# A change to a kernel

A Trainium2 kernel in raw Bass. Each change is traced through the code before it is run; then its result is given, and at the end why.

## The inputs

From the reference program:

~~~python
kernel_name = 'mk_adj_resnorm_d4_adj_r2_622e81'
~~~

The reference program's inputs, by name, type and shape:

~~~text
x: float32 [2048, 256]
adj: float32 [2048, 2048]
L0_gnn_W_stack: float32 [2, 256, 512]
L1_gnn_W: float32 [256, 256]
L2_gnn_W_neigh: float32 [256, 256]
L2_gnn_b_neigh: float32 [256]
L2_gnn_W_self: float32 [256, 256]
L2_gnn_b_self: float32 [256]
L3_gnn_W1: float32 [256, 128]
L3_gnn_b1: float32 [128]
L3_gnn_W2: float32 [128, 256]
L3_gnn_b2: float32 [256]
~~~

## The kernel

This version passes the check below. Parts that the changes do not touch are left out, as marked.

~~~python
from contextlib import ExitStack
import concourse.bass as bass
from concourse import mybir
F32 = mybir.dt.float32
F32R = mybir.dt.float32r
I32 = mybir.dt.int32
ALU = mybir.AluOpType
ACT = mybir.ActivationFunctionType
AX = mybir.AxisListType
P = 128
LO_BITS = 0xFFF
LN_EPS = 1e-5
DEG_EPS = 1e-5
SLOPE = 0.01
def before(b, u, n=1):
    for _ in range(n):
        b, u = (b, 0) if u else (b - 2, 1)
    return b, u
# ... lines 19 to 22 left out
        self.sem, self.base = sem, base
def ge(eng, signal, count):
    if isinstance(count, int) and count <= 0:
        return
    if isinstance(signal, Signal):
        eng.wait_ge(signal.sem, count + signal.base)
    else:
        eng.wait_ge(signal, count)
def alone(eng, passed):
    eng.sem_inc(passed, 1)
def adjacency_resnet(nc, x, adj, w_gat, w_gcn, w_neigh, b_neigh, w_self, b_self, w1, b1, w2, b2, out):
    N, D = x.shape
    NT = N // P
    KT = D // P
    CH = 512
    NCH = N // CH
# ... lines 39 to 46 left out
    xs_dram = nc.dram_tensor("features_scratch", (N, D), F32, kind="Internal").ap()
    rs_dram = nc.dram_tensor("self_term_scratch", (N, D), F32, kind="Internal").ap()
    xs_rows = xs_dram.rearrange("(t p) d -> t p d", p=P)
    rs_rows = rs_dram.rearrange("(t p) d -> t p d", p=P)
    ctx = ExitStack()
    with ctx:
        def sem(name):
            return ctx.enter_context(nc.semaphore(name))
        def sb(name, shape, dt=F32, scope=ctx):
            return scope.enter_context(nc.sbuf_tensor(name, shape, dt))
        keep = sb("keep", [P, NT, D])
        w2h = sb("w2h", [P, KT, 2 * D], F32R)
        w2l = sb("w2l", [P, KT, 2 * D], F32R)
        w3ah = sb("w3ah", [P, KT, HID], F32R)
        w3al = sb("w3al", [P, KT, HID], F32R)
        w3bh = sb("w3bh", [P, D], F32R)
        w3bl = sb("w3bl", [P, D], F32R)
        ident = sb("ident", [P, P])
        identr = sb("identr", [P, P], F32R)
        stat = [sb(f"stationary{u}", [P, N], F32R) for u in range(2)]
        ringh = [stat[0][:, c * CH:(c + 1) * CH] for c in range(NCH)]
        ringl = [stat[1][:, c * CH:(c + 1) * CH] for c in range(NCH)]
        xt_h = [sb(f"xt_h{u}", [P, KT, P], F32R) for u in range(2)]
        xt_l = [sb(f"xt_l{u}", [P, KT, P], F32R) for u in range(2)]
        xs = [sb(f"xs{u}", [P, D]) for u in range(2)]
# ... lines 72 to 77 stand in the diff
        rdeg = sb("rdeg", [P, NT])
        norms = sb("norm_values", [P, 2, 8])
        stats = [norms[:, u, 0:6] for u in range(2)]
        mvt = [norms[:, u, 6:8] for u in range(2)]
# ... lines 82 to 88 stand in the diff
        eps, one = const[:, 0:1], const[:, 1:2]
        row = sb("row_values", [P, 2, 2 * NCH + 3])
        mx = [row[:, u, 0:NCH] for u in range(2)]
        rs = [row[:, u, NCH:2 * NCH] for u in range(2)]
        nmax = [row[:, u, 2 * NCH:2 * NCH + 1] for u in range(2)]
        rsum = [row[:, u, 2 * NCH + 1:2 * NCH + 2] for u in range(2)]
        rinv = [row[:, u, 2 * NCH + 2:2 * NCH + 3] for u in range(2)]
        dsq = sb("dsq", [P, NT])
        gat = ExitStack()
        xtall_h = sb("xtall_h", [P, KT, N], F32R, gat)
        xtall_l = sb("xtall_l", [P, KT, N], F32R, gat)
        wst_h = sb("wst_h", [P, KT, N], F32R, gat)
        wst_l = sb("wst_l", [P, KT, N], F32R, gat)
        val = sb("val", [P, NT, 2 * D], F32R, gat)
        wht = sb("wht", [P, KT, N], F32, gat)
        prob = [sb(f"prob{u}", [P, N], F32, gat) for u in range(2)]
        arow = [sb(f"arow{u}", [P, N], F32, gat) for u in range(2)]
        whs_h = [sb(f"whs_h{u}", [P, KT, P], F32R, gat) for u in range(2)]
# ... lines 107 to 111 left out
        wn_raw = arow[0][:, 0:KT * D].rearrange("p (k n) -> p k n", k=KT)
        ws_raw = arow[0][:, KT * D:2 * KT * D].rearrange("p (k n) -> p k n", k=KT)
        w1_raw = arow[0][:, 2 * KT * D:3 * KT * D].rearrange("p (k n) -> p k n", k=KT)
        w3a_raw = arow[0][:, 3 * KT * D:3 * KT * D + KT * HID].rearrange("p (k n) -> p k n", k=KT)
        w3b_raw = arow[0][:, 3 * KT * D + KT * HID:3 * KT * D + KT * HID + D]
        bs_raw = arow[1][:, 0:D]
        gat.close()
        pm = sb("pm", [P, NT, 2 * D], F32R)
        adjt = sb("adjt", [P, NT, N])
        nat = [adjt[:, NT - 1, c * CH:(c + 1) * CH] for c in range(NCH)]
# ... lines 122 to 129 left out
        scores = ctx.enter_context(nc.psum_tensor("scores", [P, N], F32))
        tb = [ctx.enter_context(nc.psum_tensor(f"tb{i}", [P, CH], F32)) for i in range(2)]
        ob0 = ctx.enter_context(nc.psum_tensor("ob0", [P, CH], F32))
        xb0 = ctx.enter_context(nc.psum_tensor("xb0", [P, CH], F32))
        ob = [ob0, scores[:, 0:CH]]
        xb = [xb0, scores[:, CH:2 * CH]]
        jb = [scores[:, 2 * CH:3 * CH], scores[:, 3 * CH:4 * CH]]
        passed = {e: sem(f"waits_passed_{e}") for e in ("sync", "gpsimd", "scalar", "vector")}
# ... lines 138 to 162 left out
        class Gat:
            def __init__(self, l):
                def s(name, total):
                    return counter(f"gat_{name}", total)
                self.prod = s("projection_done", 4 * NCH + 1)
                self.staged = s("wht_staged", KT * NCH + 1)
                self.kept = s("wht_kept", NCH + 1)
                self.wsh = s("wst_hi", KT * NCH)
                self.wsl = s("wst_lo", KT * NCH + 1)
                self.vt = s("values_transposed", 2 * NCH)
                self.vh = s("values_hi", 2 * NCH)
                self.vl = s("values_lo", 2 * NCH + 1)
                self.adj = [s(f"adjacency_loaded_{u}", 8 * NT) for u in range(2)]
                self.xres = [s(f"residual_loaded_{u}", 8 * NT * (l == LAYERS - 1)) for u in range(2)]
                self.qh = s("query_hi", NT)
                self.q = s("query_ready", NT)
                self.sc = s("scores_ready", 4 * NT)
                self.mx = s("chunk_max", 4 * NT)
# ... lines 181 to 188 stand in the diff
                self.av = s("values_summed", 4 * NT)
                self.rsum = s("row_sum", NT)
                self.rinv = s("row_sum_inverse", NT)
                self.tmp = s("lo_half_scaled", NT)
                self.z = s("attention_scaled", NT)
                self.zx = s("residual_added", NT)
                self.new = s("rows_ready", NT)
                self.rows = s("rows_kept", NT)
                self.stat = s("statistics", NT * (l == LAYERS - 1))
                self.aggr = s("tile_mean_variance", NT * (l == LAYERS - 1))
                self.mv = s("mean_variance", NT * (l == LAYERS - 1))
                self.xtr = s("rows_transposed", NT * (l < LAYERS - 1))
                self.xth = s("rows_transposed_hi", NT * (l < LAYERS - 1))
# ... lines 202 to 207 stand in the diff
        s_dsq = sem("degree_root")
        s_dinv = sem("degree_inverses")
# ... lines 210 to 216 stand in the diff
        n_prj = sem("block1_projection")
        n_ph = sem("norm0_moving_hi")
        n_pl = sem("norm0_moving_lo")
        class Agg:
            def __init__(self, name, width, proj, norm, load_self, last):
                def s(what, total):
                    return counter(f"agg_{what}", total)
                c = name == "block1"
                self.name, self.w, self.proj, self.norm = name, width, proj, norm
                self.load_self, self.last = load_self, last
                self.nat = [s(f"adjacency_chunk{p}_loaded", 16 * NT * c) for p in range(NCH)]
                self.xres = [s(f"residual_loaded_{u}", 8 * NT * norm) for u in range(2)]
                self.rin = [s(f"self_term_loaded_{u}", 8 * NT * load_self) for u in range(2)]
                self.tr = s("adjacency_transposed", 4 * NT * c)
                self.kept = s("adjacency_kept", 4 * NT * c)
                self.front = s("front_half_ready", NT)
                self.back = s("back_half_ready", NT)
                self.ah = s("adjacency_hi", 4 * NT)
# ... lines 235 to 241 left out
                self.mv = s("mean_variance", NT * norm)
                self.sd = s("deviation", NT * norm)
                self.rstd = s("deviation_inverse", NT * norm)
                self.new = s("rows_ready", NT)
# ... lines 246 to 255 left out
        C = Agg("block1", D, (w2h, w2l, KT, 2 * D), True, False, False)
# ... lines 257 to 261 left out
        def middle(eng, a, slot):
            last = (NT - AHEAD) // 2 if a is C else NT // 2 - 1
# ... lines 264 to 266 left out
            if a is C:
# ... lines 268 to 272 left out
        def _(sp):
            per_k = "(k p) n -> p k n"
            for g in range(NCH):
                sp.dma_start(keep[:, g * TPC:(g + 1) * TPC, :], x_all[:, g * TPC:(g + 1) * TPC, :]).then_inc(s_x[g], 16)
# ... lines 277 to 285 left out
            for l, g in enumerate(G):
                if l:
                    ge(sp, G[l - 1].tr, 4 * (NT - 1))
                    sp.dma_start(wg_raw, w_gat[l].rearrange(per_k, p=P)).then_inc(s_wgraw[l], 16)
                def load(b, u):
                    t = b + u
                    ge(sp, g.msk, 4 * t - 4)
                    if not isinstance(t, int):
                        alone(sp, passed["sync"])
                    ge(sp, g.deg, t - 1)
                    if not isinstance(t, int):
                        alone(sp, passed["sync"])
                    sp.dma_start(arow[u][:, :], adj_rows[t]).then_inc(g.adj[u].sem, 16)
                    if l == LAYERS - 1:
                        ge(sp, g.rows, t - 1)
                        sp.dma_start(xres[u][:, :], x_rows[t]).then_inc(g.xres[u].sem, 16)
                if l == 0:
                    sp.wait_ge(s_wl, 3)
                    sp.wait_ge(s_w2t, 2)
                    sp.wait_ge(s_bsum, 1)
                else:
                    ge(sp, G[l - 1].msk, 4 * NT)
                    ge(sp, G[l - 1].deg, NT)
                load(0, 0)
                load(0, 1)
                with sp.Fori(1, NT // 2) as half:
                    b = 2 * half
                    load(b, 0)
                    load(b, 1)
# ... lines 315 to 332 stand in the diff
                    ge(sp, prev.rout, 16 * NT)
                if k == 0:
                    sp.wait_ge(n_prj, NT)
                    sp.dma_start(bout[:, :], b2[None, :].to_broadcast([P, D])).then_inc(s_bt, 16)
                    sp.dma_start(bhid[:, :], b1[None, :].to_broadcast([P, HID])).then_inc(s_bt, 16)
                def load_res(b, u):
                    t = b + u
                    if a.norm:
                        ge(sp, a.y, t - 1)
                        sp.dma_start(xres[u][:, :], xs_rows[t]).then_inc(a.xres[u].sem, 16)
                    if a.load_self:
                        sp.dma_start(rin[u][:, :], rs_rows[t]).then_inc(a.rin[u].sem, 16)
                def store(b, u):
                    t = b + u
                    if a.norm:
# ... lines 348 to 353 stand in the diff
                if k and a.norm:
                    src = aggs[k - 1] if aggs[k - 1].norm else aggs[k - 2]
                    for u in range(2):
                        ge(sp, src.out[u], 8 * NT)
                def slot(b, u, nat=True, fin=True):
# ... lines 359 to 367 stand in the diff
                with sp.Fori(1, last) as half:
                    slot(2 * half, 0)
                    slot(2 * half, 1)
                if a is C:
                    slot(2 * last, 0)
                    slot(2 * last, 1, nat=False)
                    with sp.Fori(last + 1, NT // 2) as half:
# ... lines 375 to 381 stand in the diff
        @block.gpsimd
        def _(pool):
            nc.gpsimd.memset(ident[:, :], 0.0).then_inc(s_id, 1)
            pool.wait_ge(s_id, 1)
            nc.gpsimd.affine_select(out=ident[:, :], in_=ident[:, :], compare_op=ALU.not_equal, fill=1.0, base=0,
                                    pattern=[[-1, P]], channel_multiplier=1).then_inc(s_id, 1)
            nc.gpsimd.memset(eps[:, :], LN_EPS).then_inc(s_cst, 1)
            nc.gpsimd.memset(one[:, :], 1.0).then_inc(s_cst, 1)
            pool.wait_ge(s_bias, 32)
            nc.gpsimd.tensor_tensor(bsum[:, :], bsum[:, :], bs_raw, ALU.add).then_inc(s_bsum, 1)
            for l, g in enumerate(G):
                def query(b, u):
                    t = b + u
                    ge(pool, g.sc, 4 * t - 4)
                    if not isinstance(t, int):
                        alone(pool, passed["gpsimd"])
                    src = wht[:, :, bass.ts(t, P)]
                    nc.gpsimd.tensor_copy(whs_h[u][:, :, :], src).then_inc(g.qh.sem, 1)
                    ge(pool, g.qh, t + 1)
                    alone(pool, passed["gpsimd"])
                    nc.gpsimd.tensor_tensor(whs_l[u][:, :, :], src, whs_h[u][:, :, :].bitcast(F32),
                                            ALU.subtract).then_inc(g.q.sem, 1)
                def mask(b, u):
                    t = b + u
                    ge(pool, g.adj[u], 8 * b + 16)
                    for c in range(NCH):
                        ge(pool, g.ex, 4 * t + c + 1)
                        cs = slice(c * CH, (c + 1) * CH)
                        nc.gpsimd.tensor_tensor(prob[u][:, cs], prob[u][:, cs], arow[u][:, cs],
                                                ALU.mult).then_inc(g.msk.sem, 1)
                def residual(b, u):
                    t = b + u
                    ge(pool, g.z, t + 1)
                    alone(pool, passed["gpsimd"])
                    nc.gpsimd.tensor_tensor(zb[u][:, :], zb[u][:, :], keep[:, t, :], ALU.add).then_inc(g.zx.sem, 1)
                def keep_rows(b, u):
                    if l < LAYERS - 1:
                        ge(pool, g.new, b + u + 1)
                        alone(pool, passed["gpsimd"])
                        nc.gpsimd.tensor_copy(keep[:, b + u, :], xs[u][:, :]).then_inc(g.rows.sem, 1)
                def slot(b, u, main=True, nxt=True, av=True, fin=True):
                    if fin:
                        keep_rows(*before(b, u, 2))
# ... lines 425 to 428 left out
                    if av:
                        residual(*before(b, u))
# ... lines 431 to 442 left out
            def term(a, b, u):
                t = b + u
                ge(pool, a.r, t + 1)
                if a is Dg:
                    ge(pool, a.rin[u], 8 * b + 16)
                    nc.gpsimd.tensor_tensor(zb[u][:, :], zb[u][:, :], rin[u][:, :], ALU.add).then_inc(a.rb.sem, 1)
                elif a is E:
                    nc.gpsimd.tensor_tensor(zb[u][:, 0:HID], zb[u][:, 0:HID], bhid[:, :], ALU.add).then_inc(a.rb.sem, 1)
                else:
                    nc.gpsimd.tensor_tensor(zb[u][:, :], zb[u][:, :], bout[:, :], ALU.add).then_inc(a.rb.sem, 1)
# ... lines 453 to 459 left out
        def _(act):
# ... lines 461 to 475 left out
            for l, g in enumerate(G):
                if l:
                    act.wait_ge(s_wgraw[l], 16)
                    ge(act, G[l - 1].prod, 4 * NCH + 1)
                    copy(wg_h[:, :, :], wg_raw).then_inc(s_wgh[l], 1)
                act.sem_inc(g.kept.sem, 1)
                with act.Fori(0, NCH) as i:
# ... lines 483 to 486 left out
                    for o in range(KT):
                        ge(act, g.prod, 4 * i + KT + o + 2)
                        alone(act, passed["scalar"])
                        copy(wst_h[:, o, bass.ts(i, CH)], scores[:, (KT + o) * CH:(KT + o + 1) * CH])\
                            .then_inc(g.wsh.sem, 1)
                    for h in range(2):
                        ge(act, g.vt, 2 * i + h + 1)
                        alone(act, passed["scalar"])
                        copy(val[:, bass.ds(i * TPC + 2 * h, 2), 0:D],
# ... lines 496 to 516 left out
                def rows_hi(b, u):
                    if l < LAYERS - 1:
                        t = b + u
                        ge(act, g.xtr, t + 1)
                        alone(act, passed["scalar"])
                        copy(xtall_h[:, :, bass.ts(t, P)],
                             xb0[:, 0:D].rearrange("p (k i) -> p k i", k=KT)).then_inc(g.xth.sem, 1)
                def slot(b, u, main=True, av=True, fin=True):
                    p = before(b, u)
# ... lines 526 to 528 left out
                    if fin:
                        rows_hi(*before(b, u, 2))
# ... lines 531 to 553 left out
            def n_deviation(first, last):
                ge(act, G[-1].mv, last)
                nc.scalar.activation(sd[:, first:last], mv[:, first:last, 1], ACT.Sqrt, bias=eps[:, :])\
                    .then_inc(s_sd0, 1)
            def n_hi(t, u):
                act.wait_ge(n_xtr, t + 1)
                ge(act, n_prj, t - 1)
                copy(xt_h[u][:, :, :], xb[u][:, 0:D].rearrange("p (k i) -> p k i", k=KT)).then_inc(n_xth, 1)
            def n_moving(t, u):
                act.wait_ge(n_prj, t + 1)
                if not isinstance(t, int):
                    alone(act, passed["scalar"])
                copy(pm[:, t, 0:D], jb[u][:, 0:D], scale=dinv[:, bass.ds(t, 1)]).then_inc(n_ph, 1)
            def keep_adj(t, c):
                ge(act, C.tr, 4 * t + c + 1)
                if not isinstance(t, int):
                    alone(act, passed["scalar"])
# ... lines 571 to 574 left out
            ge(act, G[0].deg, NT)
            nc.scalar.activation(dsq[:, :], deg[:, :], ACT.Sqrt, bias=one[:, :]).then_inc(s_dsq, 1)
# ... lines 577 to 601 left out
            def parts(k, a):
                w, prev = a.w, aggs[k - 1] if k else None
                def split(q):
# ... lines 605 to 607 left out
                    copy(pm[:, js, 0:w], keep[:, js, 0:w]).then_inc(a.ph.sem, 1)
                def rows_hi(b, u):
                    t = b + u
                    if a.proj:
# ... lines 612 to 614 left out
                        copy(xt_h[u][:, 0:kt, :], xb[u][:, 0:kt * P].rearrange("p (k i) -> p k i", k=kt))\
                            .then_inc(a.xth.sem, 1)
                def lo_half(b, u):
# ... lines 618 to 620 left out
                    alone(act, passed["scalar"])
                    kw = {}
                    if a is C:
                        kw = {"scale": dinv[:, bass.ds(t, 1)]}
                    elif a is Dg:
                        kw = {"scale": rdeg[:, bass.ds(t, 1)]}
                    copy(tmp[:, 0:w], ob[u][:, w:2 * w], **kw).then_inc(a.tmp.sem, 1)
                def deviation(b, u):
                    t = b + u
                    if a.norm:
                        ge(act, a.mv, t + 1)
                        nc.scalar.activation(sd[:, u:u + 1], mv[:, u, 1:2], ACT.Sqrt, bias=eps[:, :])\
                            .then_inc(a.sd.sem, 1)
                def keep_proj(b, u):
                    t = b + u
                    if a.proj:
                        width = min(D, a.proj[3])
                        ge(act, a.prj, t + 1)
                        alone(act, passed["scalar"])
                        copy(keep[:, t, 0:width], jb[u][:, 0:width]).then_inc(a.pk.sem, 1)
                return split, rows_hi, lo_half, deviation, keep_proj
            def general():
                for k, a in enumerate(aggs):
                    split, rows_hi, lo_half, deviation, keep_proj = parts(k, a)
                    def hi(t, c):
                        n = 4 * t + c
                        if a is C:
                            ge(act, a.kept, n + 1)
                        ge(act, a.mm, n - 3)
                        alone(act, passed["scalar"])
                        copy(ringh[c], adjt[:, t, c * CH:(c + 1) * CH]).then_inc(a.ah.sem, 1)
                    def slot(b, u, main=True, nxt=True, ep=True, fin=True, fresh=True):
                        t = b + u
                        p, pp = before(b, u), before(b, u, 2)
                        fresh = fresh and a is C
# ... lines 656 to 693 left out
            def exact():
                def front(k, b, u):
# ... lines 696 to 698 left out
                    if a is C:
                        ge(act, a.kept, 4 * t + 2)
                    ge(act, a.mm, 4 * t - 6)
                    alone(act, passed["scalar"])
                    copy(stat[u][:, 0:N // 2], adjt[:, t, 0:N // 2]).then_inc(a.front.sem, 1)
                for k, a in enumerate(aggs):
                    _, rows_hi, lo_half, deviation, keep_proj = parts(k, a)
                    def slot(b, u, nxt=True, ep=True, fin=True, fresh=True):
                        p, pp, n = before(b, u), before(b, u, 2), after(b, u)
# ... lines 708 to 711 left out
                        if nxt and a is not C:
                            front(k, *n)
                        if a is C and fresh:
# ... lines 715 to 717 left out
                        if a is C and fresh:
# ... lines 719 to 721 left out
                        if a is C and fresh:
                            keep_adj(b + u + AHEAD, 2)
                        if a is C and nxt:
                            front(k, *n)
                        if a is C and fresh:
# ... lines 727 to 754 left out
            low = act.value_load(anylow[0:1, 0:1])
            with act.If(low > 0):
# ... lines 757 to 760 left out
        def _(dve):
            dve.wait_ge(s_id, 2)
            nc.vector.tensor_copy(identr[:, :], ident[:, :]).then_inc(s_idr, 1)
# ... lines 764 to 779 left out
            for l, g in enumerate(G):
# ... lines 781 to 783 left out
                with dve.Fori(0, NCH) as i:
                    ge(dve, g.staged, KT * i + KT + 1)
                    nc.vector.tensor_copy(wht[:, :, bass.ts(i, CH)], wht_g[:, :, :]).then_inc(g.kept.sem, 1)
                    for o in range(KT):
                        ge(dve, g.wsh, KT * i + o + 1)
                        rest(wst_l[:, o, bass.ts(i, CH)], scores[:, (KT + o) * CH:(KT + o + 1) * CH],
                             wst_h[:, o, bass.ts(i, CH)]).then_inc(g.wsl.sem, 1)
                    for h in range(2):
                        ge(dve, g.vh, 2 * i + h + 1)
                        two = bass.ds(i * TPC + 2 * h, 2)
                        rest(val[:, two, D:2 * D], tb[h][:, :].rearrange("p (a d) -> p a d", a=2),
                             val[:, two, 0:D]).then_inc(g.vl.sem, 1)
                def chunk_max(b, u, c):
# ... lines 797 to 800 left out
                    nc.vector.reduce_max(mx[u][:, c:c + 1], scores[:, c * CH:(c + 1) * CH], AX.X)\
                        .then_inc(g.mx.sem, 1)
                def row_max(b, u):
# ... lines 804 to 806 left out
                    nc.vector.reduce_max(nmax[u][:, :], mx[u][:, :], AX.X, negate=True).then_inc(g.nmax.sem, 1)
# ... lines 808 to 812 left out
                def row_sum(b, u):
                    t = b + u
                    ge(dve, g.ex, 4 * t + 4)
                    nc.vector.reduce_sum(rsum[u][:, :], rs[u][:, :], AX.X).then_inc(g.rsum.sem, 1)
# ... lines 817 to 819 left out
                def degree(b, u):
                    if l == 0:
                        t = b + u
                        ge(dve, g.adj[u], 8 * b + 16)
                        nc.vector.reduce_sum(deg[:, bass.ds(t, 1)], arow[u][:, :], AX.X).then_inc(g.deg.sem, 1)
                def low_bits(b, u):
                    if l == 1:
                        t = b + u
                        ge(dve, g.msk, 4 * t + 4)
                        raw = arow[u][:, :].bitcast(I32)
                        nc.vector.tensor_scalar(raw, raw, LO_BITS, None, ALU.bitwise_and).then_inc(g.low.sem, 1)
                        ge(dve, g.low, t + 1)
                        nc.vector.tensor_reduce(bits[:, bass.ds(t, 1)], raw, AX.X, ALU.max).then_inc(g.deg.sem, 1)
                def scaled(b, u):
# ... lines 834 to 836 left out
                    ge(dve, g.new, t - 1)
                    nc.vector.scalar_tensor_tensor(zb[u][:, :], ob0[:, 0:D], rinv[u][:, :], tmp[:, :],
                                                   ALU.mult, ALU.add).then_inc(g.z.sem, 1)
                def finish(b, u):
                    t = b + u
                    ge(dve, g.zx, t + 1)
                    if l == LAYERS - 1:
                        nc.vector.scalar_tensor_tensor(keep[:, t, :], zb[u][:, :], SLOPE, zb[u][:, :],
                                                       ALU.mult, ALU.max).then_inc(g.new.sem, 1)
# ... lines 846 to 848 left out
                    nc.vector.scalar_tensor_tensor(xs[u][:, :], zb[u][:, :], SLOPE, zb[u][:, :],
                                                   ALU.mult, ALU.max).then_inc(g.new.sem, 1)
                def finish2(b, u):
                    t = b + u
                    ge(dve, g.new, t + 1)
                    ge(dve, g.xres[u], 8 * b + 16)
                    nc.vector.tensor_tensor(keep[:, t, :], keep[:, t, :], xres[u][:, :], ALU.add)\
                        .then_inc(g.rows.sem, 1)
                def finish3(b, u):
# ... lines 858 to 860 left out
                    alone(dve, passed["vector"])
                    nc.vector.bn_stats(stats[u][:, :], keep[:, t, :]).then_inc(g.stat.sem, 1)
                def finish4(b, u):
                    t = b + u
                    ge(dve, g.stat, t + 1)
                    ge(dve, g.mv, t - 1)
                    alone(dve, passed["vector"])
                    nc.vector.bn_aggr(mvt[u][:, :], stats[u][:, :]).then_inc(g.aggr.sem, 1)
                def finish5(b, u):
                    t = b + u
                    ge(dve, g.aggr, t + 1)
                    nc.vector.tensor_copy(mv[:, t, :], mvt[u][:, :]).then_inc(g.mv.sem, 1)
                def rows_lo(b, u):
                    if l < LAYERS - 1:
                        t = b + u
                        ge(dve, g.xth, t + 1)
                        cols = bass.ts(t, P)
                        rest(xtall_l[:, :, cols], xb0[:, 0:D].rearrange("p (k i) -> p k i", k=KT),
                             xtall_h[:, :, cols]).then_inc(g.xtl.sem, 1)
                def slot(b, u, main=True, av=True, fin=True):
                    p, pp = before(b, u), before(b, u, 2)
# ... lines 882 to 911 left out
                        row_sum(*p)
                    if main:
                        degree(b, u)
                    if av:
                        low_bits(*p)
                        scaled(*p)
                slot(0, 0, av=False, fin=False)
                slot(0, 1, fin=False)
                slot(2, 0)
                slot(2, 1)
                with dve.Fori(2, NT // 2) as half:
                    b = 2 * half
                    slot(b, 0)
                    slot(b, 1)
                if l < LAYERS - 1:
                    slot(NT, 0, main=False)
                    slot(NT, 1, main=False, av=False)
# ... lines 929 to 940 stand in the diff
                ge(dve, n_prj, t - 1)
                rest(xt_l[u][:, :, :], xb[u][:, 0:D].rearrange("p (k i) -> p k i", k=KT), xt_h[u][:, :, :])\
                    .then_inc(n_xtl, 1)
            def n_moving(t, u):
                dve.wait_ge(n_ph, t + 1)
                nc.vector.scalar_tensor_tensor(pm[:, t, D:2 * D], jb[u][:, 0:D], dinv[:, bass.ds(t, 1)],
                                               pm[:, t, 0:D].bitcast(F32), ALU.mult, ALU.subtract)\
                    .then_inc(n_pl, 1)
            lo(NT - 2, 1, 0)
            nc.vector.tensor_scalar(rdeg[:, :], deg[:, :], DEG_EPS, None, ALU.add).then_inc(s_dpl, 1)
            lo(NT - 2, 1, 1)
            finish(NT - 2, 0)
            dve.wait_ge(s_dpl, 1)
            nc.vector.reciprocal(rdeg[:, :], rdeg[:, :]).then_inc(s_dinv, 1)
            dve.wait_ge(s_dsq, 1)
            nc.vector.reciprocal(dinv[:, :], dsq[:, :]).then_inc(s_dinv, 1)
            finish2(NT - 2, 0)
            row_sum(NT - 2, 1)
            lo(NT - 2, 1, 2)
            n_inverse(0, NT - 2, 1)
            finish3(NT - 2, 0)
            ge(dve, G[0].rows, NT)
            ge(dve, G[0].xtr, NT)
            n_rows(0, 0)
            lo(NT - 2, 1, 3)
            n_rows(1, 1)
            finish4(NT - 2, 0)
            n_lo(0, 0)
# ... lines 969 to 996 stand in the diff
            n_lo(NT - 1, 1)
            n_moving(NT - 2, 0)
            dve.wait_ge(s_any, 1)
            nc.vector.tensor_copy(anylow[:, :], ob[1][0:1, 0:1]).then_inc(s_flag, 1)
            n_moving(NT - 1, 1)
            def parts(k, a):
                w, prev = a.w, aggs[k - 1] if k else None
                def split(q):
                    js = slice(q * TPC, (q + 1) * TPC)
                    ge(dve, a.ph, q + 1)
                    rest(pm[:, js, w:2 * w], keep[:, js, 0:w], pm[:, js, 0:w]).then_inc(a.pl.sem, 1)
                def rows_lo(b, u):
                    t = b + u
                    if a.proj:
                        kt = a.proj[2]
                        ge(dve, a.xth, t + 1)
                        ge(dve, a.prj, t - 1)
                        rest(xt_l[u][:, 0:kt, :], xb[u][:, 0:kt * P].rearrange("p (k i) -> p k i", k=kt),
                             xt_h[u][:, 0:kt, :]).then_inc(a.xtl.sem, 1)
                def total(b, u):
                    t = b + u
                    ge(dve, a.tmp, t + 1)
                    dst, o = zb[u][:, 0:w], ob[u][:, 0:w]
                    if a in (C, Dg):
                        d = dinv if a is C else rdeg
                        nc.vector.scalar_tensor_tensor(dst, o, d[:, bass.ds(t, 1)], tmp[:, 0:w],
                                                       ALU.mult, ALU.add).then_inc(a.r.sem, 1)
                    else:
                        nc.vector.tensor_tensor(dst, o, tmp[:, 0:w], ALU.add).then_inc(a.r.sem, 1)
# ... lines 1026 to 1033 stand in the diff
                            ge(dve, prev.xtr, NT)
                def residual(b, u):
                    t = b + u
                    if a is C:
                        ge(dve, a.r, t + 1)
                    else:
                        ge(dve, a.rb, t + 1)
                    if not a.norm:
                        rows_free(b, u)
                        ge(dve, a.xtr, t - 1)
                        nc.vector.tensor_scalar(xs[u][:, 0:w], zb[u][:, 0:w], 0.0, None, ALU.max)\
                            .then_inc(a.new.sem, 1)
                        return
                    ge(dve, a.xres[u], 8 * b + 16)
                    if a.last:
                        nc.vector.tensor_tensor(zb[u][:, :], zb[u][:, :], xres[u][:, :], ALU.add).then_inc(a.y.sem, 1)
                    else:
                        nc.vector.scalar_tensor_tensor(zb[u][:, :], zb[u][:, :], 0.0, xres[u][:, :],
                                                       ALU.max, ALU.add).then_inc(a.y.sem, 1)
                    ge(dve, a.y, t + 1)
                    nc.vector.bn_stats(stats[u][:, :], zb[u][:, :]).then_inc(a.stat.sem, 1)
                    ge(dve, a.stat, t + 1)
                    ge(dve, a.sd, t - 1)
                    alone(dve, passed["vector"])
                    nc.vector.bn_aggr(mv[:, u, :], stats[u][:, :]).then_inc(a.mv.sem, 1)
                def norm(b, u):
# ... lines 1060 to 1063 left out
                    nc.vector.reciprocal(rstd[:, u:u + 1], sd[:, u:u + 1]).then_inc(a.rstd.sem, 1)
                    ge(dve, a.rstd, t + 1)
# ... lines 1066 to 1069 left out
                    nc.vector.tensor_scalar(xs[u][:, :], zb[u][:, :], mv[:, u, 0:1], rstd[:, u:u + 1],
                                            ALU.subtract, ALU.mult).then_inc(a.new.sem, 1)
                def self_term(b, u):
                    t = b + u
                    if a is C:
# ... lines 1075 to 1080 left out
            def general():
                for k, a in enumerate(aggs):
# ... lines 1083 to 1088 left out
                    def slot(b, u, main=True, nxt=True, ep=True, fin=True, fresh=True):
                        t = b + u
                        p, pp = before(b, u), before(b, u, 2)
# ... lines 1092 to 1122 left out
            def exact():
                def back(k, b, u):
# ... lines 1125 to 1127 left out
                    if a is C:
                        ge(dve, a.kept, 4 * t + 4)
                    ge(dve, a.mm, 4 * t - 4)
                    nc.vector.tensor_copy(stat[u][:, N // 2:N], adjt[:, t, N // 2:N]).then_inc(a.back.sem, 1)
                for k, a in enumerate(aggs):
                    _, rows_lo, total, residual, norm, self_term = parts(k, a)
                    def slot(b, u, nxt=True, ep=True, fin=True, fresh=True):
                        p, pp, n = before(b, u), before(b, u, 2), after(b, u)
# ... lines 1136 to 1139 left out
                        if nxt and a is not C:
# ... lines 1141 to 1146 left out
                        if nxt and a is C:
# ... lines 1148 to 1177 left out
            low = dve.value_load(anylow[0:1, 0:1])
            with dve.If(low > 0):
# ... lines 1180 to 1183 left out
        def _(pe):
# ... lines 1185 to 1192 left out
            for g in range(NCH):
                pe.wait_ge(s_x[g], 16)
                for k in range(KT):
                    ge(pe, s_x0l, KT * (g - 1) + k + 1)
                    for a in range(TPC):
                        last = nc.tensor.transpose(tb[k][:, a * P:(a + 1) * P],
                                                   keep[:, g * TPC + a, k * P:(k + 1) * P], ident[:, :])
                    last.then_inc(s_x0t, 1)
            pe.wait_ge(s_wraw, 5 * 16)
            for k in range(KT):
                pe.wait_ge(s_x0l, KT * (NCH - 1) + k + 1)
                for i, raw in enumerate((wn_raw, ws_raw)):
                    for o in range(KT):
                        at = i * D + o * P
                        last = nc.tensor.transpose(tb[k][:, at:at + P], raw[:, o, k * P:(k + 1) * P], ident[:, :])
                last.then_inc(s_w2t, 1)
            pe.wait_ge(s_w2l, KT)
            for l, g in enumerate(G):
                pe.wait_ge(s_wgl[l], 1)
                if l:
                    ge(pe, G[l - 1].xtl, NT)
                    ge(pe, G[l - 1].ex, 4 * NT)
# ... lines 1215 to 1218 left out
                with pe.Fori(0, NCH) as i:
                    gs = bass.ts(i, CH)
# ... lines 1221 to 1231 left out
                    for h in range(2):
                        for a in range(2):
                            for k in range(KT):
                                at = a * D + k * P
                                last = nc.tensor.transpose(tb[h][:, at:at + P],
                                                           wht_g[:, k, (2 * h + a) * P:(2 * h + a + 1) * P],
                                                           ident[:, :])
# ... lines 1239 to 1249 left out
                def turn(b, u, c):
                    n = 4 * (b + u) + c
                    ge(pe, g.msk, n + 1)
                    ge(pe, g.al, n - 1)
                    for q in range(TPC):
                        j = c * TPC + q
                        last = nc.tensor.transpose(tb[c % 2][:, q * P:(q + 1) * P], prob[u][:, j * P:(j + 1) * P],
                                                   ident[:, :])
# ... lines 1258 to 1269 left out
                def rows(b, u):
                    if l < LAYERS - 1:
                        t = b + u
                        ge(pe, g.new, t + 1)
                        ge(pe, g.xtl, t)
                        for k in range(KT):
                            last = nc.tensor.transpose(xb0[:, k * P:(k + 1) * P], xs[u][:, k * P:(k + 1) * P],
                                                       ident[:, :])
                        last.then_inc(g.xtr.sem, 1)
                def slot(b, u, main=True, av=True, fin=True):
                    p = before(b, u)
# ... lines 1281 to 1288 left out
                    if fin:
                        rows(*before(b, u, 2))
                    if main:
                        score(b, u, NCH - 1)
                    if av:
                        attend(*p, 0)
                        turn(*p, 2)
                        attend(*p, 1)
                        turn(*p, 3)
                        attend(*p, 2)
                        attend(*p, 3)
                slot(0, 0, av=False, fin=False)
                slot(0, 1, fin=False)
                slot(2, 0)
                slot(2, 1)
                with pe.Fori(2, NT // 2) as half:
                    b = 2 * half
                    slot(b, 0)
                    slot(b, 1)
# ... lines 1308 to 1320 stand in the diff
                ge(pe, n_pl, t - 1)
                exact3(jb[u][:, 0:D], [(xt_h[u][:, k, :], xt_l[u][:, k, :], w1h[:, k, :], w1l[:, k, :])
                                       for k in range(KT)]).then_inc(n_prj, 1)
            def turn_adj(t, c):
                n = 4 * t + c
                ge(pe, C.nat[c], 16 * t + 16)
                ge(pe, C.kept, n - 1)
                if isinstance(n, int) and n < 2:
                    ge(pe, G[-1].al, 4 * NT)
                for q in range(TPC):
                    last = nc.tensor.transpose(tb[c % 2][:, q * P:(q + 1) * P], nat[c][:, q * P:(q + 1) * P],
                                               ident[:, :])
                last.then_inc(C.tr.sem, 1)
            turn(NT - 2, 1, 0)
            turn(NT - 2, 1, 1)
            attend(NT - 2, 1, 0)
            turn(NT - 2, 1, 2)
            attend(NT - 2, 1, 1)
            turn(NT - 2, 1, 3)
            attend(NT - 2, 1, 2)
            n_rows(0, 0)
            attend(NT - 2, 1, 3)
            turn_adj(0, 0)
# ... lines 1344 to 1357 stand in the diff
                for c in range(NCH):
                    n_step(q, c)
            n_step(AHEAD - 1, 0)
            n_step(AHEAD - 1, 1)
            pe.wait_ge(s_bits, 1)
            pe.wait_ge(s_cst, 2)
            mm(ob[1][0:1, 0:1], lowbits[:, :], one[:, :], True, True).then_inc(s_any, 1)
            n_step(AHEAD - 1, 2)
            n_step(AHEAD - 1, 3)
            n_proj(NT - 1, 1)
            pe.wait_ge(s_idr, 1)
            def parts(k, a):
                prev = aggs[k - 1] if k else None
                def begin(b, u, c):
                    t = b + u
                    if not k and isinstance(t, int) and t < 2:
                        ge(pe, n_pl, TPC * (c + 1))
# ... lines 1375 to 1381 left out
                def rows(b, u):
                    t = b + u
                    if a.proj:
                        ge(pe, a.new, t + 1)
# ... lines 1386 to 1388 left out
                        for h in range(a.proj[2]):
                            hs = slice(h * P, (h + 1) * P)
                            last = nc.tensor.transpose(xb[u][:, hs], xs[u][:, hs], ident[:, :])
                        last.then_inc(a.xtr.sem, 1)
                def project(b, u):
                    t = b + u
                    if a.proj:
# ... lines 1396 to 1399 left out
                        if k and isinstance(t, int) and t < 2 and prev.proj:
                            ge(pe, prev.pk, NT)
                            if prev is C:
                                ge(pe, prev.rt, NT)
                        ge(pe, a.pk, t - 1)
                        if a is C:
# ... lines 1406 to 1409 left out
            def general():
                for k, a in enumerate(aggs):
                    begin, rows, project = parts(k, a)
                    w = a.w
                    def main_sum(b, u, c):
# ... lines 1415 to 1417 left out
                        for q in range(TPC):
# ... lines 1419 to 1422 left out
                            last = mm(ob[u][:, 0:w], ringl[c][:, qs], pm[:, j, 0:w], False, end and a is not C)
                        if c == NCH - 1 and a is C:
                            last = mm(ob[u][:, 0:2 * w], identr[:, :], pm[:, t, :], False, True)
                        last.then_inc(a.mm.sem, 1)
                    def slot(b, u, main=True, ep=True, fin=True, fresh=True):
                        for c in range(NCH):
                            if main:
                                main_sum(b, u, c)
                            if a is C and fresh:
                                turn_adj(b + u + AHEAD, c)
                            if c == 1 and fin:
                                project(*before(b, u, 2))
                        if ep:
                            rows(*before(b, u))
# ... lines 1437 to 1445 left out
            def exact():
                def main_sum(k, b, u, c, signals=1):
# ... lines 1448 to 1454 left out
                    for q in range(TPC):
                        j = c * TPC + q
                        last = mm(ob[u][:, 0:2 * w], stat[u][:, j * P:(j + 1) * P], pm[:, j, 0:2 * w], j == 0,
                                  j == NT - 1 and a is not C)
                        if TPC - signals <= q < TPC - 1:
                            last.then_inc(a.mm.sem, 1)
                    if c == NCH - 1 and a is C:
# ... lines 1462 to 1464 left out
                for k, a in enumerate(aggs):
                    _, rows, project = parts(k, a)
                    def slot(b, u, ep=True, fin=True, fresh=True):
                        for c in range(NCH):
                            main_sum(k, b, u, c)
                            if a is C and fresh:
                                turn_adj(b + u + AHEAD, c)
                            if c == 1 and fin:
                                project(*before(b, u, 2))
                        if ep:
                            rows(*before(b, u))
# ... lines 1476 to 1497 left out
            low = pe.value_load(anylow[0:1, 0:1])
            with pe.If(low > 0):
# ... lines 1500 to 1520 left out
~~~

## The check

Each version is built for the chip and then run in the instruction-level simulator with its race detector on. The run must end, and the outputs must be finite and agree with the reference within bounds. A version can fail by a data race, a semaphore race, a deadlock, NaN or inf, wrong values, a read of memory that it has not written, or a refusal by the build. The simulator fills memory that was never written with NaN and refuses most reads of bytes that still belong to an earlier tile.

## Change 1, to the kernel above

~~~diff
--- before.py
+++ after.py
@@ -72,6 +72,7 @@
         tmp = sb("tmp", [P, D])
         zb = [sb(f"zb{u}", [P, D]) for u in range(2)]
         xres = [sb(f"xres{u}", [P, D]) for u in range(2)]
+        nrow = xs + zb
         bsum = sb("bsum", [P, D])
         deg = sb("deg", [P, NT])
         dinv = sb("dinv", [P, NT])
@@ -82,7 +83,7 @@
         mv = sb("mv", [P, NT, 2])
         sd = sb("sd", [P, NT])
         rstd = sb("rstd", [P, NT])
-        bits = sb("bits", [P, NT])
+        bits = sb("bits", [P, NT - 1 + 2 * NCH])
         lowbits = sb("lowbits", [P, 1])
         anylow = sb("anylow", [1, 1], I32)
         const = sb("constants", [P, 2])
@@ -181,8 +182,8 @@
                 self.nmax = s("row_max", NT)
                 self.ex = s("exp_done", 4 * NT)
                 self.msk = s("masked", 4 * NT)
-                self.low = s("low_bits_masked", NT * (l == 1))
-                self.deg = s("degree_or_low_bits", NT)
+                self.low = s("low_bits_masked", (NT - 1) * (l == 1))
+                self.deg = s("degree_or_low_bits", NT - (l == 1))
                 self.tr = s("probs_transposed", 4 * NT)
                 self.ah = s("probs_hi", 4 * NT)
                 self.al = s("probs_lo", 4 * NT)
@@ -202,6 +203,7 @@
                 self.xtl = s("rows_transposed_lo", NT * (l < LAYERS - 1))
         G = [Gat(l) for l in range(LAYERS)]
         s_bits = sem("low_bits_ready")
+        s_last = sem("last_low_bits")
         s_any = sem("low_bits_summed")
         s_flag = sem("low_bits_flag_ready")
         s_dpl = sem("degree_plus_eps")
@@ -210,7 +212,7 @@
         s_sd0 = sem("norm0_deviation")
         s_rstd0 = sem("norm0_inverse")
         n_new = sem("norm0_rows")
-        n_out = [sem(f"norm0_rows_stored_{u}") for u in range(2)]
+        n_out = [sem(f"norm0_rows_stored_{c}") for c in range(NCH)]
         n_xtr = sem("norm0_transposed")
         n_xth = sem("norm0_hi")
         n_xtl = sem("norm0_lo")
@@ -315,18 +317,18 @@
             def load_nat(t, c):
                 ge(sp, C.tr, 4 * t + c - 3)
                 sp.dma_start(nat[c], adj_rows[t][:, c * CH:(c + 1) * CH]).then_inc(C.nat[c].sem, 16)
-            def store0(t, u):
+            def store0(t, c):
                 sp.wait_ge(n_new, t + 1)
-                sp.dma_start(xs_rows[t], xs[u][:, :]).then_inc(n_out[u], 16)
+                sp.dma_start(xs_rows[t], nrow[c][:, :]).then_inc(n_out[c], 16)
             ge(sp, G[-1].prod, 4 * NCH + 1)
             for c in range(NCH):
                 load_nat(0, c)
             with sp.Fori(0, NT // NCH) as q:
                 for c in range(NCH):
-                    store0(NCH * q + c, c % 2)
+                    store0(NCH * q + c, c)
                     load_nat(q + 1, c)
-            for u in range(2):
-                sp.wait_ge(n_out[u], 8 * NT)
+            for c in range(NCH):
+                sp.wait_ge(n_out[c], 16 * NT // NCH)
             for k, a in enumerate(aggs):
                 prev = aggs[k - 1] if k else None
                 if a.load_self:
@@ -348,6 +350,8 @@
                         ge(sp, a.new, t + 1)
                         dst = out_rows if a.last else xs_rows
                         sp.dma_start(dst[t], xs[u][:, :]).then_inc(a.out[u].sem, 16)
+                def store_self(b, u):
+                    t = b + u
                     if a is C:
                         ge(sp, a.rt, t + 1)
                         sp.dma_start(rs_rows[t], rst[:, :]).then_inc(a.rout.sem, 16)
@@ -359,9 +363,11 @@
                     if fin:
                         store(*before(b, u, 2))
                     load_res(b, u)
-                    if a is C and nat:
-                        for c in range(NCH):
+                    for c in range(NCH):
+                        if a is C and nat:
                             load_nat(b + u + AHEAD + 1, c)
+                        if c == 1 and fin:
+                            store_self(*before(b, u, 2))
                 slot(0, 0, fin=False)
                 slot(0, 1, fin=False)
                 last = (NT - AHEAD) // 2 - 1 if a is C else NT // 2
@@ -375,7 +381,9 @@
                         slot(2 * half, 0, nat=False)
                         slot(2 * half, 1, nat=False)
                 store(NT - 2, 0)
+                store_self(NT - 2, 0)
                 store(NT - 2, 1)
+                store_self(NT - 2, 1)
             for u in range(2):
                 ge(sp, F.out[u], 8 * NT)
             ge(sp, C.rout, 16 * NT)
@@ -929,12 +937,14 @@
             def n_inverse(first, last, times):
                 dve.wait_ge(s_sd0, times)
                 nc.vector.reciprocal(rstd[:, first:last], sd[:, first:last]).then_inc(s_rstd0, 1)
-            def n_rows(t, u):
+            def n_rows(t, c):
                 if isinstance(t, int):
                     dve.wait_ge(s_rstd0, 1 if t < NT - 2 else 2)
-                ge(dve, n_xtr, t - 1)
-                ge(dve, n_out[u], 8 * (t - u))
-                nc.vector.tensor_scalar(xs[u][:, :], keep[:, t, :], mv[:, t, 0:1], rstd[:, bass.ds(t, 1)],
+                    if 2 <= t < NCH:
+                        ge(dve, G[-1].new, NT - 3 + t)
+                ge(dve, n_xtr, t - NCH + 1)
+                ge(dve, n_out[c], 4 * (t - c))
+                nc.vector.tensor_scalar(nrow[c][:, :], keep[:, t, :], mv[:, t, 0:1], rstd[:, bass.ds(t, 1)],
                                         ALU.subtract, ALU.mult).then_inc(n_new, 1)
             def n_lo(t, u):
                 dve.wait_ge(n_xth, t + 1)
@@ -969,28 +979,38 @@
             finish5(NT - 2, 0)
             scaled(NT - 2, 1)
             dve.wait_ge(s_dinv, 2)
-            n_rows(2, 0)
+            n_rows(2, 2)
             n_lo(1, 1)
             n_moving(0, 0)
             finish(NT - 2, 1)
-            n_rows(3, 1)
             finish2(NT - 2, 1)
+            n_rows(3, 3)
             n_lo(2, 0)
             finish3(NT - 2, 1)
             n_moving(1, 1)
             finish4(NT - 2, 1)
             finish5(NT - 2, 1)
             def n_step(q, c):
-                n_rows(NCH * q + c, c % 2)
+                n_rows(NCH * q + c, c)
                 n_lo(NCH * q + c - 1, 1 - c % 2)
                 n_moving(NCH * q + c - 2, c % 2)
+            PIECE = N // (2 * NCH)
+            def last_low_bits(q, c):
+                n = NCH * (q - 1) + c
+                raw = arow[1][:, bass.ts(n, PIECE)].bitcast(I32)
+                nc.vector.tensor_scalar(raw, raw, LO_BITS, None, ALU.bitwise_and).then_inc(s_last, 1)
+                dve.wait_ge(s_last, 2 * n + 1)
+                alone(dve, passed["vector"])
+                nc.vector.tensor_reduce(bits[:, bass.ds(NT - 1 + n, 1)], raw, AX.X, ALU.max).then_inc(s_last, 1)
+            ge(dve, G[1].msk, 4 * NT)
+            ge(dve, G[1].deg, NT - 1)
             with dve.Fori(1, AHEAD - 1) as q:
                 for c in range(NCH):
                     n_step(q, c)
+                    last_low_bits(q, c)
             n_inverse(NT - 2, NT, 2)
-            low_bits(NT - 2, 1)
-            ge(dve, G[1].deg, NT)
             n_step(AHEAD - 1, 0)
+            dve.wait_ge(s_last, 4 * NCH)
             nc.vector.tensor_reduce(lowbits[:, :], bits[:, :], AX.X, ALU.max).then_inc(s_bits, 1)
             for c in range(1, NCH):
                 n_step(AHEAD - 1, c)
@@ -1026,8 +1046,9 @@
                 def rows_free(b, u):
                     if isinstance(b, int) and b == 0:
                         if not k:
-                            dve.wait_ge(n_out[u], 8 * NT)
                             dve.wait_ge(n_xtr, NT)
+                            for c in range(NCH):
+                                dve.wait_ge(n_out[c], 16 * NT // NCH)
                         else:
                             if prev.norm:
                                 ge(dve, prev.out[u], 8 * NT)
@@ -1308,13 +1329,15 @@
                 if l < LAYERS - 1:
                     slot(NT, 0, main=False)
                     slot(NT, 1, main=False, av=False)
-            def n_rows(t, u):
+            def n_rows(t, c):
+                u = c % 2
                 pe.wait_ge(n_new, t + 1)
                 ge(pe, n_xtl, t - 1)
                 if isinstance(t, int) and t < 2:
                     ge(pe, G[-1].ex, 4 * NT)
                 for k in range(KT):
-                    last = nc.tensor.transpose(xb[u][:, k * P:(k + 1) * P], xs[u][:, k * P:(k + 1) * P], ident[:, :])
+                    last = nc.tensor.transpose(xb[u][:, k * P:(k + 1) * P], nrow[c][:, k * P:(k + 1) * P],
+                                               ident[:, :])
                 last.then_inc(n_xtr, 1)
             def n_proj(t, u):
                 pe.wait_ge(n_xtl, t + 1)
@@ -1344,14 +1367,14 @@
             n_rows(1, 1)
             turn_adj(0, 1)
             n_proj(0, 0)
-            n_rows(2, 0)
+            n_rows(2, 2)
             turn_adj(0, 2)
             n_proj(1, 1)
-            n_rows(3, 1)
+            n_rows(3, 3)
             turn_adj(0, 3)
             n_proj(2, 0)
             def n_step(q, c):
-                n_rows(NCH * q + c, c % 2)
+                n_rows(NCH * q + c, c)
                 turn_adj(q, c)
                 n_proj(NCH * q + c - 1, 1 - c % 2)
             with pe.Fori(1, AHEAD - 1) as q:
~~~

### Trace

1. The hunks, in order.
   - `nrow = xs + zb` is a four-entry view list: xs0, xs1, zb0, zb1.
   - `bits` becomes `[P, NT - 1 + 2 * NCH]`.
   - The totals of `low` and `deg` for layer 1 drop by one.
   - `s_last` is added, and `n_out` has four members.
   - SP: `store0` is indexed by c, and its final waits change.
   - SP: `store_self` is split from `store` and placed after chunk 1. The tail calls both.
   - DVE: `n_rows(t, c)` has new waits and destination. `n_rows(3, 3)` moves behind `finish2(NT - 2, 1)`.
   - DVE: `last_low_bits` replaces `low_bits(NT - 2, 1)`.
   - DVE: `rows_free` waits on all `n_out`.
   - PE: `n_rows` reads `nrow[c]` into `xb[c % 2]`.

2. Sizes. `scores` [P, N] feeds four CH=512 slices, so N=2048, NT=16, NCH=4. `tb[h]` split as (a d) with a=2 gives D=256, KT=2. `n_step(AHEAD - 1, c)` must end at tile 15, so AHEAD=4. `low_bits` after the loop acts on layer 1, so LAYERS=2. `bits` grows from 64 to 92 bytes per partition. The full SBUF total cannot be formed, since allocations are left out; the growth is 28 bytes.

3. Are the four-slot waits right on DVE? `ge(dve, n_xtr, t - NCH + 1)`: t=2 gives -1 and is skipped, t=3 gives 0, t=4 gives 1 (tile 0 transposed, the last user of xs0), t=9 gives 6 (tile 5), t=15 gives 12 (tile 11). `ge(dve, n_out[c], 4 * (t - c))`: t=4 gives 16, t=9 (c=1) gives 32, t=15 (c=3) gives 48. These equal 16 times the earlier stores on that semaphore. Since store t+4 needs rows written after store t landed, one semaphore never has two DMAs in flight. Final waits are 16*16//4 = 64, which is four stores of 16. Both buffer hazards close there.

4. zb0 and zb1 still belong to attention tiles 14 and 15 when first borrowed. Does `n_rows(2, 2)` overwrite a live value? Its new wait is `G[-1].new >= NT - 3 + t` = 15, reached by `finish(NT - 2, 0)`, the reader of zb0; Pool's `residual` came before through `g.zx`. For t=3 the wait is 16, and `finish(NT - 2, 1)` now stands before it. `finish2` and later read `keep`, not zb. Later trips have no attention user of zb.

5. Can the moved calls form a cycle? DVE runs n_rows(2), n_lo(1), n_moving(0), finish(15), finish2(15), n_rows(3), n_lo(2). PE runs n_proj(0), n_rows(2), turn_adj, n_proj(1), n_rows(3). `n_lo(1)` needs n_xth 2, from n_rows(1). `n_moving(0)` needs n_ph 1, from n_proj(0). finish needs zx 16 from Pool after `scaled(NT - 2, 1)`, already issued. finish2 needs an xres load already requested. None of these needs n_new 4. In the loop, DVE tile t needs store t-4, and SP reaches that store after a `load_nat` waiting for C.tr = t-4, a transpose behind PE's n_rows(t-5). The chain runs only backwards in tile number.

6. PE side: `n_rows(2, 2)` uses u=0 and xb0 as before, `n_rows(3, 3)` uses xb[1]. The wait `n_xtl >= t - 1` still frees xb[u] from tile t-2.

7. `last_low_bits`: q=1,2 and c=0..3 give n=0..7, PIECE=256, covering columns 0..2047 of arow[1] once. n=0: the AND raises s_last to 1, the wait is 1, the reduce makes 2. n=3: 7, wait 7, then 8. n=7: 15, wait 15, then 16. The later wait is 4*NCH=16. All increments are by DVE and each wait needs every increment issued so far, so no other increment can satisfy it. This also supplies the completion wait that the Trainium skill, on the Vector engine, demands for a same-engine read after write.

8. Are all 23 columns of `bits` written before the reduce? Layer-1 slots run `low_bits(*p)` up to p=(14,0), so columns 0..14, 15 increments of `deg`, waited as `NT - 1`. Pieces write 15..22. SP's layer-1 waits on `g.deg` reach only t-1 = 14, and the NT wait is on G[0], whose total stays 16. The AND in place needs Pool's mask of tile 15 finished: `ge(dve, G[1].msk, 4 * NT)` is before the loop. That mask depends on nothing later on DVE.

9. arow[1] overlaps the later `adjt`. By printed sizes pm takes 32 KiB, then adjt tiles of 8 KiB; arow1 starts 136 KiB in, inside tile 13. Tile 13 is kept only in a late block-1 slot, after PE has waited on `s_bits`, which follows the s_last wait. No overlap is live.

10. `store_self`: SP slot t issues load_nat(t+5, 0) and (t+5, 1), needing turn_adj(t+4, 0) and (t+4, 1). It then waits for rt of t-2, produced from PE's project after chunk 1 of slot t. PE needs load_nat(t+5, ·) only in the next slot, so no cycle. Stores are tiles 0..13 in the slots plus 14 and 15, total 16*16 as `rout` expects.

11. Who orders block 1's first use of zb after the borrowed stores? `total(0, 0)` writes zb0, while store0(14, 2) read zb0. DVE's own wait for 64 is in `rows_free`, whose call for a norm block is not printed and belongs to the xs write, after total. PE's transposes of zb0 are ordered by PE order and `a.tmp`. For the DMA, another path is possible. SP issues load_nat(5, c) only after all n_out reach 64. PE's turn_adj(5, 0) waits for that load, and ScalarE's keep_adj(5, 0) waits for that transpose. If it precedes `lo_half(0, 0)` in slot (0, 1), then `a.tmp` carries the order to `total`. Those slot lines are left out.

12. For zb1, `residual(0, 0)` waits for `a.xres[0]`, whose load SP issues after all four n_out waits; a DVE `total(0, 1)` placed after it is ordered. The zb0 write of step 11 depends on unseen lines.

13. Operands: DVE and PE only see SBUF zb in place of xs, same shape and dtype. The I32 bitcast and F32 output match the earlier low-bits code. Three semaphores are added; the total is not printed.

14. Weighing: counts, first-trip guards, the split reduction and the SP reordering all agree. The riskiest new access is block 1's write of zb0 against the store of tile 14. The printed SP order, n_out waits before load_nat(5, ·), gives a likely ordering path, and no printed line shows it broken. Next in risk is `n_rows(2, 2)` into zb0, closed by the `G[-1].new` wait. The forecast is a pass, with a data race as the remaining possibility.

Verdict before the run: it passes the check (chance of passing: 76 in 100).

### Result

The version passed the check.

## Why change 1 passed

A near version failed with a data race:

~~~text
RaceCondition: Single-core race (core 0)
WRITE(zb1) without proper synchronization with prior op READ(zb1) which is DVE instruction #604, but this WRITE is only synchronized with DVE instructions through #600.
Prior Instruction I-4923 : DVE TensorScalarPtr wait:S[gat_residual_added]>=32 out=[dt.float32@keep_set+3840:[[4096, 128], [1, 256]]] in=[dt.float32@zb1_set:[[256, 128], [1, 256]], 0.01, dt.float32@zb1_set:[[256, 128], [1, 256]]] op0=AluOpType.mult reverse0=False op1=AluOpType.max reverse1=False apply_transpose=False is_tensor_scalar_addr=False is_scalar_tensor_tensor=True is_tensor_tensor_scan=False negate_second_output=False  update:S[gat_rows_ready]++1
[cut]
~~~

From that version to this one:

~~~diff
--- before.py
+++ after.py
@@ -941,4 +941,6 @@
                 if isinstance(t, int):
                     dve.wait_ge(s_rstd0, 1 if t < NT - 2 else 2)
+                    if 2 <= t < NCH:
+                        ge(dve, G[-1].new, NT - 3 + t)
                 ge(dve, n_xtr, t - NCH + 1)
                 ge(dve, n_out[c], 4 * (t - c))
@@ -982,6 +984,6 @@
             n_moving(0, 0)
             finish(NT - 2, 1)
+            finish2(NT - 2, 1)
             n_rows(3, 3)
-            finish2(NT - 2, 1)
             n_lo(2, 0)
             finish3(NT - 2, 1)
~~~

It could most easily break where `nrow = xs + zb` lends `zb1` to the norm while attention tile 15 is still finishing. `finish(NT - 2, 1)` reads `zb1`, and `n_rows(3, 3)` soon writes it on the same DVE queue.

The message states the rule: the WRITE of `zb1` must be synchronized with the READ. The read is DVE instruction #604, but the write was ordered only through #600. The cited op is `finish` for tile 15: its output `keep_set+3840` is 15 × 256, and it increments `gat_rows_ready`. The message does not print the writer. It is likely `n_rows(3, 3)`, which followed `finish(NT - 2, 1)` in the near version without a wait on that increment.

Here `n_rows` has `ge(dve, G[-1].new, NT - 3 + t)`, which is 16 for t = 3, the increment made by tile 15. The swap also puts `finish2(NT - 2, 1)` first, and its own `ge(dve, g.new, t + 1)` is the same wait. By the code either would suffice; neither alone was run. For `zb0`, `finish2(NT - 2, 0)` already waits for 15 before `n_rows(2, 2)`, which fits a message that names `zb1`.

Later reuse is held by the `n_xtr` and `n_out[c]` waits. Whether the near version's order would damage data on a chip is not run.

The trace in hindsight. The forecast was right. Step 4 decided it: it gives the wait of 16 for t = 3 after `finish(NT - 2, 1)`. It did not note that `finish2` makes the same waits, 15 for tile 14 and 16 for tile 15. Step 14 ranked other accesses above the write of `zb1`, the place where the near version broke.



Step 11 rested on left-out slot lines and guessed the path through `keep_adj(5, 0)`. The pass shows that the simulator found the `zb0` write ordered, but not by which path. The pass also settles, for the build, the SBUF total and the semaphore count that steps 2 and 13 left open. Step 9's overlay offsets assume that the allocator hands out space in order from where `gat` is opened; the allocations up to `arow`, and `pm` and `adjt` after `gat.close()`, are all printed.

To carry over. When a change lends a live buffer to another phase on the same engine, check that a wait or an explicit drain orders the first borrowed write after the completion of the last old reader, even if that reader stands just before it on the same queue.
